# A change to a kernel

A Trainium2 kernel in Tile for eight cores. Each change is traced through the code before it is run; then its result is given, and at the end why.

## The inputs

From the reference program:

~~~python
kernel_name = 'mk_early_fusion_d1_tok_img1024_r4_171921'
~~~

The reference program's inputs, by name, type and shape, before any split over the cores:

~~~text
x: bfloat16 [16, 3, 112, 112]
txt: bfloat16 [16, 77, 256]
L0_tok_W: bfloat16 [256, 768]
L0_tok_b: bfloat16 [256]
L0_attn_W_attn: bfloat16 [3072, 256]
L0_attn_b_attn: bfloat16 [3072]
L0_attn_W_proj: bfloat16 [256, 1024]
L0_attn_b_proj: bfloat16 [256]
L0_ffn_in_proj_w: bfloat16 [4, 768, 256]
L0_ffn_in_proj_b: bfloat16 [4, 768]
L0_ffn_out_proj_w: bfloat16 [4, 256, 256]
L0_ffn_out_proj_b: bfloat16 [4, 256]
L0_ffn_ln1_w: bfloat16 [4, 256]
L0_ffn_ln1_b: bfloat16 [4, 256]
L0_ffn_lin1_w: bfloat16 [4, 1024, 256]
L0_ffn_lin1_b: bfloat16 [4, 1024]
L0_ffn_lin2_w: bfloat16 [4, 256, 1024]
L0_ffn_lin2_b: bfloat16 [4, 256]
L0_ffn_ln2_w: bfloat16 [4, 256]
L0_ffn_ln2_b: bfloat16 [4, 256]
L0_ffn_gate_w: bfloat16 [4, 256]
L0_ffn_gate_b: bfloat16 [4]
~~~

## The kernel

This version passes the check below. Parts that the changes do not touch are left out, as marked.

~~~python
from concourse import mybir
import concourse.bass as bass
BF = mybir.dt.bfloat16
F32 = mybir.dt.float32
U32 = mybir.dt.uint32
ACT = mybir.ActivationFunctionType
OP = mybir.AluOpType
ET = mybir.EngineType
T = 126
EPS = 1e-5
GROUP = [list(range(8))]
PAIRS = ("core_a", "core_b")
# ... lines 13 to 30 left out
def O(**c):
    return ("op", list(c.items()), False)
def N(**c):
    return ("op", list(c.items()), True)
class Cost(float):
    cols = None
def pe(cols, n=1, dyn=0):
    c = Cost(max(cols / 1950.0, n * 0.03, dyn * 0.107))
    c.cols = cols
    return c
class Proc:
    def __init__(self, gen, prio, t):
        self.gen, self.prio, self.ready, self.pend, self.eng, self.req = gen, prio, t, t, None, None
class Sched:
    def __init__(self, banks, filler):
        self.t = {e: 0.0 for e in "PAVG"}
        self.t["P"] = 0.8
# ... lines 48 to 54 stand in the diff
        self.procs.append(p)
        self.step(p, None)
    def step(self, p, val):
        while True:
            try:
                r = p.gen.send(val)
            except StopIteration:
                self.procs.remove(p)
# ... lines 63 to 69 stand in the diff
            elif r[0] == "set":
                r[1].t = max(p.ready, p.pend)
            elif r[0] == "add":
                self.add(r[1], p.prio if len(r) < 3 else r[2], max(p.ready, p.pend))
            else:
                p.req = r
                return
    def start(self, p):
        r = p.req
# ... lines 79 to 85 stand in the diff
            s = max(self.t[e], p.ready + lat)
            if best is None or s + c < best[0] + best[1]:
                best = (s, c, e)
        return best
    def run(self):
        while self.procs:
            cand = [(self.start(p), p) for p in self.procs]
            cand = [(s, p) for s, p in cand if s is not None]
            assert cand, "nothing can run"
            lo = min(s[0] for s, _ in cand)
            s, p = min((x for x in cand if x[0][0] <= lo + 0.06), key=lambda x: (x[1].prio, x[0][0]))
            if s[1]:
                s, p = min((x for x in cand if x[0][1] and x[0][2] == s[2] and x[0][0] < s[0] + 0.5 * s[1]
                            and (x[1] is p or x[1].prio < p.prio - 0.3)), key=lambda x: (x[1].prio, x[0][0]))
            r = p.req
            if r[0] == "wait":
# ... lines 102 to 108 stand in the diff
                if s[2] == "P":
                    while s[0] - self.t["P"] > 0.3:
                        self.recent = [x for x in self.recent if x[0] > self.t["P"] - 3.4]
                        if sum(x[1] for x in self.recent) < 6000:
                            self.filler()
                            self.recent.append((self.t["P"], 512))
                            self.t["P"] += 0.27
                        else:
                            self.t["P"] += 0.1
                    self.recent = [x for x in self.recent if x[0] > self.t["P"] - 3.4]
                    if self.warm and sum(x[1] for x in self.recent) < 3300:
                        self.filler()
                        self.recent.append((self.t["P"], 512))
# ... lines 122 to 124 left out
                    self.recent.append((s[0], s[1] * 1200 if c is None else c))
# ... lines 126 to 128 left out
                if r[2]:
                    p.pend = max(p.pend, end)
                else:
                    p.ready = end
                self.step(p, s[2])
class K:
    def __init__(self, tc, ins, outs):
        self.tc, self.nc, self.ins, self.out = tc, tc.nc, ins, outs[0]
    def loads(self):
        nc, sb, ins = self.nc, self.sb, self.ins
# ... lines 139 to 186 left out
    def consts(self):
        nc, sb = self.nc, self.sb
        g, v = nc.gpsimd, nc.vector
        def tile(shape, dt, name):
            t = sb.tile(shape, dt, name=name)
            setattr(self, name, t)
            return t
# ... lines 194 to 257 left out
        g.memset(res[96:128], 0.0)
        for n in ("x", "h2", "acc"):
            tile([T, 2, 256], F32, n)
        tile([T, 96], F32, "rz")
        tile([T, 8], F32, "es")
        tile([128, 2, 2, T], BF, "x2T")
        tile([128, 2, 2, T], BF, "hT")
        tile([128, 8, 2, 2, T], BF, "qk_")
        tile([128, 2, 2, 147], BF, "xT")
        tile([128, 6, 256], BF, "wT")
        tile([128, 4, 1024], BF, "wa")
        tile([128, 8, 512], BF, "wa2")
# ... lines 270 to 276 stand in the diff
        elif e == "V":
            self.nc.vector.tensor_copy(out=out, in_=in_)
        else:
            self.nc.gpsimd.tensor_copy(out=out, in_=in_)
    def mul(self, *a, **k):
        self.nc.tensor.matmul(*a, **k)
    def tr(self, out, in_):
        n = in_.partition_size()
        self.nc.tensor.transpose(out, in_, self.idb[0:n, 0:n])
    def sel(self, r, n):
        return self.idb[:, r:r + n].unsqueeze(2).to_broadcast([128, n, T])
    def wblock(self, blocks, out, ev):
        n = len(blocks)
        yield ("bank", 1)
        pt = self.mm((128, 1024), BF)
        for i in range(0, n, 4):
            yield O(P=pe(128, 1) * min(4, n - i))
            for j in range(i, min(n, i + 4)):
# ... lines 295 to 301 stand in the diff
        sh = self.sh[idx]
        n = len(order) * 128
        every = self.wa2 if name == "a" else self.sb.tile([128, 8, n], BF, name=f"w_{name}")
        if name != "a":
            setattr(self, "w" + name, every[:].rearrange("p r f -> p (r f)"))
        yield ("wait", self.dma["s" + name])
        mine = sh[:].rearrange("p a b -> p (a b)")
        yield from self.wblock([sh[:, b, :] for b in order], mine, Event())
        with tc.collective(replica_groups=GROUP, shared_outs=[every[:]], sems=1, stream=name) as cc:
            (recv,) = cc.sems
            cc.remote_dma_broadcast_einops(every[:], mine, remote_sem=recv, repeat="R p f -> S p R f")
            cc.wait_inc(recv, 16, acquire=[every[:]])
# ... lines 314 to 316 left out
    def image(self):
# ... lines 318 to 320 left out
        for h in range(2):
            e = yield N(A=0.85, V=0.55)
            self.cp(e, xB[:, h].rearrange("j w (p i) -> j w p i", i=16),
                    self.xA[:, h * 8:h * 8 + 8, :].rearrange("j p (w i) -> j w p i", i=16))
        yield ("join",)
        yield ("bank", 1)
        px = self.mm((128, 2, 7, 42), BF)
        yield O(P=0.5)
        for h in range(2):
            for w in range(7):
                self.tr(px[:, h, w, :], xB[:, h, w, :])
        for h, e in enumerate("AV"):
# ... lines 333 to 339 stand in the diff
        ph = self.mm((98, 256))
        yield O(P=pe(7 * 256))
        for i in range(6):
            self.mul(ph[:], lhsT=self.xT[:, i % 2].rearrange("p b j -> p (b j)")[:, i // 2::3], rhs=self.wT[:, i, :],
                     start=(i == 0), stop=False)
        self.mul(ph[:], lhsT=self.esel[:, 0, 0:98], rhs=self.rows1[:, 0:256], start=False, stop=True)
        xn = sb.tile([98, 256], BF, name="xni")
        yield from self.norm(ph[:], xn[:])
        self.hi = sb.tile([98, 256], BF, name="hi")
# ... lines 349 to 355 stand in the diff
        yield O(P=0.12)
        for k in range(2):
# ... lines 358 to 364 stand in the diff
        yield ("wait", self.dma["txt"])
        mv = w.tile([77, 2, 2], F32, name="mvt", bufs=1)
        for b in range(2):
            st = w.tile([T, 6], F32, name="st")
            yield O(V=0.35)
            nc.vector.bn_stats(out=st[0:77], in_=self.txt[:, b, :])
            yield O(V=0.08)
            nc.vector.bn_aggr(out=mv[:, b, :], in_=st[0:77])
        rs = w.tile([77, 2], F32, name="rst", bufs=1)
        yield O(A=0.19)
        nc.scalar.activation(out=rs[:], in_=mv[:, :, 1], func=ACT.Ln, bias=self.eps[0:77, :])
        yield O(A=0.1)
        nc.scalar.activation(out=rs[:], in_=rs[:], func=ACT.Exp, scale=-0.5)
        xn = sb.tile([77, 2, 256], BF, name="xnt")
        yield ("bank", 1)
        pt = self.mm((128, 2, 2, 78), BF)
        for b in range(2):
            yield O(V=0.28)
            nc.vector.tensor_scalar(out=xn[:, b, :], in0=self.txt[:, b, :], scalar1=mv[:, b, 0:1], scalar2=rs[:, b:b + 1],
                                    op0=OP.subtract, op1=OP.mult)
        yield O(P=0.2)
        for b in range(2):
            for k in range(2):
# ... lines 388 to 394 stand in the diff
        n = src.partition_size()
        st = w.tile([T, 6], F32, name="st")
        yield O(V=cost)
        nc.vector.bn_stats(out=st[0:n], in_=src)
        mv = w.tile([T, 2], F32, name="mv")
        yield O(V=0.08)
        nc.vector.bn_aggr(out=mv[0:n], in_=st[0:n])
        rs = w.tile([T, 1], F32, name="rs")
        yield O(A=0.19)
        nc.scalar.activation(out=rs[0:n], in_=mv[0:n, 1:2], func=ACT.Ln, bias=self.eps[0:n, :])
        yield O(A=0.1)
        nc.scalar.activation(out=rs[0:n], in_=rs[0:n], func=ACT.Exp, scale=-0.5)
        return mv[0:n], rs[0:n]
    def norm(self, src, dst):
        mv, rs = yield from self.stats(src)
        yield O(V=0.45)
        self.nc.vector.tensor_scalar(out=dst, in0=src, scalar1=mv[:, 0:1], scalar2=rs, op0=OP.subtract, op1=OP.mult)
    def tables(self):
        nc = self.nc
        yield ("wait", self.dma["g"])
        yield ("bank", 1)
        pg = self.mm((128, 8), BF)
        yield O(P=0.1)
        for k in range(2):
# ... lines 419 to 425 stand in the diff
        nc = self.nc
        for n in ("hT", "tT", f"wa{c // 2}"):
            yield ("wait", self.ev[n])
        yield ("bank", 1)
        pq = self.mm((128, 2, 2 * T))
        for i in range(2):
            biased = i == 0 or c == 0
            yield O(P=pe(252 * (2 + biased)))
            if biased:
                self.mul(pq[:, i, :], lhsT=self.bt[:], rhs=self.idb[:, i * 8 + c:i * 8 + c + 1].to_broadcast([128, 2 * T]),
                         start=True, stop=False)
            for k in range(2):
                o = ((c % 2 * 2 + i) * 2 + k) * 128
                self.mul(pq[:, i, :], lhsT=self.wa[:, c // 2, o:o + 128], rhs=self.hT[:, k].rearrange("p b t -> p (b t)"),
# ... lines 440 to 446 stand in the diff
            yield ("wait", self.ev[n])
        yield ("bank", 1)
        pv = self.mm((T, 512))
        yield O(P=pe(1536))
        o = half * 512
        self.mul(pv[:], lhsT=self.esel[:, 0, :], rhs=self.rows1[:, 512 + o:1024 + o], start=True, stop=False)
        for k in range(2):
            self.mul(pv[:], lhsT=self.hT[:, k, b, :], rhs=self.wa2[:, half * 4:half * 4 + 4, k * 128:k * 128 + 128],
# ... lines 455 to 461 stand in the diff
        yield ("wait", self.ev["qk0"])
        yield ("bank", 1)
        pb = self.mm((T, 2, T))
        yield O(P=0.2)
        self.mul(pb[:, 0, :], lhsT=self.qk_[0:64, 0, 0, b, :], rhs=self.qk_[0:64, 0, 1, b, :], start=True, stop=True)
        s0 = w.tile([T, T], F32, name="s0", bufs=2)
        yield O(V=0.2)
        nc.vector.scalar_tensor_tensor(out=s0[:], in0=pb[:, 0, :], scalar=0.0, in1=self.sl[:], op0=OP.max, op1=OP.mult)
        yield O(P=0.28)
        self.mul(pb[:, 1, :], lhsT=self.tri[:], rhs=s0[:], start=True, stop=True)
        ff = pb[:, 1, :]
        wk = w.tile([T, T], F32, name="wk", bufs=2)
        yield O(V=0.2)
        nc.vector.scalar_tensor_tensor(out=wk[:], in0=ff, scalar=-1.0, in1=self.neg[:], op0=OP.mult, op1=OP.add)
        ec = w.tile([T, T], F32, name="ec", bufs=2)
        yield N(A=0.3)
        nc.scalar.activation(out=ec[:], in_=ff, func=ACT.Exp, scale=-1.0)
        nff = sb.tile([T, T], F32, name=f"nff{b}")
# ... lines 480 to 486 stand in the diff
            nc.vector.max(out=m8[:], in_=wk[:])
            yield O(V=0.2)
            nc.vector.match_replace(out=wk[:], in_to_replace=m8[:], in_values=wk[:], imm_value=-3e38)
        keep = sb.tile([T, T], F32, name=f"keep{b}")
        yield O(V=0.2)
        nc.vector.scalar_tensor_tensor(out=keep[:], in0=wk[:], scalar=-2e38, in1=self.dg[:], op0=OP.is_lt, op1=OP.max)
        m = w.tile([T, T], BF, name="m", bufs=2)
        yield O(V=0.2)
        nc.vector.tensor_tensor(out=m[:], in0=keep[:], in1=ec[:], op=OP.mult)
        self.nff[b] = (nff, keep)
        yield ("bank", 1)
        pt = self.mm((T, T), BF)
        yield O(P=0.08)
        self.tr(pt[:], m[:])
# ... lines 501 to 507 stand in the diff
        for c in range(4):
            yield ("wait", self.ev[f"qk{g * 4 + c}"])
        pT = self.pT[b][:, g]
        if self.safe:
            for r in range(2):
                rr = slice(r * 64, r * 64 + 64)
                yield from self.safe_p(pT[:, r], [(self.qk_[rr, g * 4 + c, 0, b, :], self.qk_[rr, g * 4 + c, 1, b, :])
                                                  for c in range(4)], 0.125, self.nff[b][0])
            yield ("set", self.ev[f"p{b}{g}"])
            return
        yield ("bank", 2)
        s = [self.mm((T, 4, T)) for _ in range(2)]
        yield O(P=idle(0.55, 504))
        for c in range(4):
            for r in range(2):
                rr = slice(r * 64, r * 64 + 64)
                self.mul(s[r][:, c, :], lhsT=self.qk_[rr, g * 4 + c, 1, b, :], rhs=self.qk_[rr, g * 4 + c, 0, b, :],
                         start=True, stop=True)
        for r in range(2):
            yield N(A=0.57)
# ... lines 528 to 534 stand in the diff
        yield O(V=0.6)
        v = pT.rearrange("k r c q -> k (r c) q")
        nc.vector.tensor_tensor(out=v, in0=v, in1=self.mT[b][:].unsqueeze(1).to_broadcast([T, 8, T]), op=OP.mult)
        yield ("set", self.ev[f"p{b}{g}"])
    def safe_p(self, out, qk, scale, bias):
# ... lines 540 to 545 stand in the diff
        t = w.tile([T, 4, T], F32, name="sf_t", bufs=1)
        mx = w.tile([T, 4], F32, name="sf_m", bufs=1)
        yield O(V=0.6)
        nc.vector.tensor_scalar(out=t[:], in0=s[:], scalar1=scale, scalar2=None, op0=OP.mult)
        if bias is not None:
            yield O(V=0.6)
            nc.vector.tensor_tensor(out=t[:], in0=t[:], in1=bias[:].unsqueeze(1).to_broadcast([T, 4, T]), op=OP.add)
        yield O(V=0.6)
        nc.vector.reduce_max(out=mx[:], in_=t[:], axis=mybir.AxisListType.X)
        yield O(V=0.6)
        nc.vector.tensor_tensor(out=t[:], in0=t[:], in1=mx[:].unsqueeze(2).to_broadcast([T, 4, T]), op=OP.subtract)
# ... lines 557 to 569 stand in the diff
        yn = w.tile([T, 16, 64], BF, name="yn", bufs=2)
        for half in range(2):
            yield ("wait", self.ev[f"v{b}{half}"])
        done = [Event() for _ in range(4)]
        def scale(h0, n, py):
            rz = self.rz[:, b * 16 + h0:b * 16 + h0 + n]
            yield O(V=0.09)
            nc.vector.reciprocal(out=rz, in_=py[:, :, 64])
# ... lines 578 to 584 stand in the diff
            yield ("bank", 1)
            py = self.mm((T, n, 65))
            yield O(P=pe(65 * n, 2 * n))
            for i in range(n):
                h = h0 + i
                self.mul(py[:, i, :], lhsT=pT[:, h // 8, h % 2, h % 8 // 2, :], rhs=self.vA[:, b, h, :], start=True, stop=True)
            yield ("add", scale(h0, n, py))
        for d in done:
            yield ("wait", d)
        yield ("set", self.ev[f"y{b}"])
        ynf = yn[:].rearrange("q h d -> q (h d)")
        yT = w.tile([128, 8, T], BF, name="yT", bufs=2)
        yield ("bank", 3)
        pt = [self.mm((128, 4, T), BF) for _ in range(2)]
        po = self.mm((T, 256))
        yield N(P=pe(768))
        self.mul(po[:], lhsT=self.esel[:, 0, :], rhs=self.rows1[:, 256:512], start=True, stop=False)
        self.mul(po[:], lhsT=self.shift[:], rhs=self.txt[:, b, :], start=False, stop=False)
        self.mul(po[:], lhsT=self.shI[:, b, :], rhs=self.hi[:], start=False, stop=False)
        yield O(P=pe(1024))
        for c in range(8):
            self.tr(pt[c // 4][:, c % 4, :], ynf[:, c * 128:c * 128 + 128])
        for i, e in enumerate("VA"):
# ... lines 608 to 614 stand in the diff
            self.mul(po[:], lhsT=yT[:, c, :], rhs=self.wa2[:, c, 256:512], start=False, stop=(c == 7))
        yield ("set", self.ev[f"po{b}"])
        h2 = self.h2[:, b, :]
        yield from self.norm(po[:], self.x[:, b, :])
        yield ("add", self.gate(b), 1)
# ... lines 620 to 626 stand in the diff
        e = yield O(A=0.27, V=0.2)
        self.cp(e, xb[:], self.x[:, b, :])
        yield ("bank", 1)
        pt = self.mm((128, 2, T), BF)
        yield O(P=0.15)
        for k in range(2):
# ... lines 633 to 639 stand in the diff
        yield ("bank", 1)
        ps = self.mm((128, 16))
        yield O(P=idle(0.5))
        for k in range(2):
            self.mul(ps[:, k:k + 1], lhsT=self.x[:, b, k * 128:k * 128 + 128], rhs=self.colf[0:T, :], start=True, stop=True)
        xm = w.tile([128, 2], F32, name="xm", bufs=2)
        yield O(V=0.08)
        nc.vector.tensor_scalar(out=xm[:], in0=ps[:, 0:2], scalar1=1.0 / T, scalar2=None, op0=OP.mult)
        yield O(P=idle(0.4))
        for k in range(2):
            self.mul(ps[0:1, 4:8], lhsT=xm[:, k:k + 1], rhs=self.gT[:, k * 4:k * 4 + 4], start=(k == 0), stop=(k == 1))
        lg = w.tile([1, 8], F32, name="lg", bufs=2)
        nc.gpsimd.memset(lg[:, 4:8], -1e30)
        yield O(V=0.08)
        nc.vector.tensor_tensor(out=lg[:, 0:4], in0=ps[0:1, 4:8], in1=self.gbf[:], op=OP.add)
        mx = w.tile([1, 8], F32, name="mx", bufs=2)
        ix = self.ix[b]
        yield O(V=0.16)
        nc.vector.max_with_indices(out_max=mx[:], out_indices=ix[:], in_=lg[:])
        yield ("add", self.gatew(b, mx, ps))
        self.S.warm = not self.safe
        yield O(P=idle(1.9))
# ... lines 662 to 670 left out
    def gatew(self, b, mx, ps):
        nc, sb, w = self.nc, self.sb, self.work
        ng = w.tile([1, 1], F32, name="ng", bufs=2)
        yield O(V=0.08)
        nc.vector.tensor_scalar(out=ng[:], in0=mx[:, 0:1], scalar1=-1.0, scalar2=None, op0=OP.mult)
        ge = w.tile([1, 4], F32, name="ge", bufs=2)
        gs = w.tile([1, 1], F32, name="gs", bufs=2)
        yield O(A=0.3)
        nc.scalar.activation(out=ge[:], in_=mx[:, 0:4], func=ACT.Exp, bias=ng[:], accum_out=gs[:])
        yield O(V=0.08)
        nc.vector.reciprocal(out=gs[:], in_=gs[:])
        yield O(V=0.14)
        nc.vector.tensor_scalar(out=ge[:, 0:2], in0=ge[:, 0:2], scalar1=gs[:], scalar2=None, op0=OP.mult)
        yield O(P=idle(0.45))
        self.mul(ps[:, 8:10], lhsT=self.onesf[:], rhs=ge[:, 0:2], start=True, stop=True)
# ... lines 686 to 692 stand in the diff
            nc.vector.tensor_scalar(out=gl[:, s, :], in0=self.esel[:, 3, :], scalar1=gv[:, s:s + 1], scalar2=None, op0=OP.mult)
        yield ("wait", self.ev[f"e{b}"])
        yield ("bank", 1)
        pa = self.mm((T, 256))
        yield O(P=0.45)
        for s in range(2):
            self.mul(pa[:], lhsT=gl[:, s, :], rhs=self.erows[:, bass.ds(self.exp_of[b][s] * 256, 256)], start=(s == 0), stop=(s == 1))
# ... lines 700 to 706 stand in the diff
        yield ("wait", self.ev[f"x2T{b}"])
        yield ("wait", self.ev[f"e{b}"])
        e = self.exp_of[b][slot]
        base = e * 2048
        xT = self.x2T[:, b]
        tab = self.etab[:].rearrange("p e f -> p (e f)")[:, bass.ds(e * 128, 128)]
        row = self.erows[:, bass.ds(e * 256, 256)]
        yield ("bank", 2)
        pq = self.mm((128, 512))
        pk = self.mm((128, 512))
        pqv = pq[:, 0:2 * T].rearrange("p (c t) -> p c t", c=2)
        pkv = pk[:, 0:2 * T].rearrange("p (c t) -> p c t", c=2)
        def proj(dst, m):
# ... lines 720 to 723 left out
        yield O(P=pe(504, 4, 4))
        for m in (2, 3):
            proj(pkv[:, m - 2, :], m)
        yield O(P=pe(756, 5, 5))
        self.mul(pqv, lhsT=tab, rhs=self.sel(0, 2), start=True, stop=True)
        for m in (0, 1):
            proj(pqv[:, m, :], m)
        self.mul(pq[:, 256:268], lhsT=tab, rhs=self.idb[:, 8:20], start=True, stop=True)
        qm = w.tile([128, 2, 2, T], BF, name="qm", bufs=3)
        kT = w.tile([128, 2, T], BF, name="kf", bufs=3)
        nw = self.nw[b * 2 + slot] = w.tile([128, 12], F32, name="nw")
        yield ("add", self.keys(b, slot, kT, pk, pkv, row, base), 10 + b * 2 + slot)
        eng = yield O(A=0.72, V=0.78)
        for p in range(2):
            if eng == "A":
                nc.scalar.activation(out=qm[:, p], in_=pqv, func=ACT.Identity, scale=self.par[:, p:p + 1])
            else:
                nc.vector.tensor_scalar(out=qm[:, p], in0=pqv, scalar1=self.par[:, p:p + 1], scalar2=None, op0=OP.mult)
        yield ("wait", self.ev[f"k{b * 2 + slot}"])
# ... lines 743 to 749 stand in the diff
            if self.safe:
                for r in (half * 2, half * 2 + 1):
                    rr = slice(r * 32, r * 32 + 32)
                    yield from self.safe_p(pT[:, r], [(qm[rr, i % 2, i // 2, :], kT[rr, i // 2, :]) for i in range(4)], 0.25, None)
                yield ("set", self.ev[f"f{b * 2 + slot}{half}"])
                continue
            yield ("bank", 2)
            s = [self.mm((T, 4, T)) for _ in range(2)]
            yield O(P=idle(0.36, 252))
            for c in range(2):
                for r in range(2):
                    rr = slice((half * 2 + r) * 32, (half * 2 + r) * 32 + 32)
                    self.mul(s[r][:, c * 2:c * 2 + 2, :], lhsT=kT[rr, c, :], rhs=qm[rr, :, c, :], start=True, stop=True)
# ... lines 763 to 767 left out
        yield ("bank", 1)
        po = self.mm((T, 16, 17))
        yield O(P=0.9)
        for r in range(4):
            for c in range(2):
                for p in range(2):
                    h = c * 8 + r * 2 + p
                    self.mul(po[:, h, :], lhsT=pT[:, r, c * 2 + p, :], rhs=v[:, h, :], start=True, stop=True)
        i0 = 32 + (b * 2 + slot) * 16
        rz = self.rz[:, i0:i0 + 16]
        yield O(V=0.1)
        nc.vector.reciprocal(out=rz, in_=po[:, :, 16])
        yield ("set", self.ev[f"z{b * 2 + slot}"])
# ... lines 781 to 787 stand in the diff
        yield O(P=0.25)
        for k in range(2):
            self.tr(pt[:, k, :], onf[:, k * 128:k * 128 + 128])
# ... lines 791 to 797 stand in the diff
        self.mul(pr[:], lhsT=self.esel[:, 0, :], rhs=row, start=True, stop=False)
        for k in range(2):
            self.mul(pr[:, k * 128:k * 128 + 128], lhsT=xT[:, k, :], rhs=self.idb[:], start=False, stop=False)
        for k in range(2):
            self.mul(pr[:], lhsT=oT[:, k, :], rhs=self.wi[:, bass.ds(base + k * 1024 + 768, 256)], start=False, stop=(k == 1))
# ... lines 803 to 809 stand in the diff
        yield O(P=0.25)
        for k in range(2):
            self.tr(p1[:, k, :], n1[:, k * 128:k * 128 + 128])
        x1 = w.tile([128, 2, T], BF, name="x1", bufs=3)
        nw = self.nw[b * 2 + slot]
        eng = yield O(V=0.52, A=0.69)
        for k in range(2):
            if eng == "A":
                nc.scalar.activation(out=x1[:, k, :], in_=p1[:, k, :], func=ACT.Identity, scale=nw[:, 8 + k:9 + k],
                                     bias=nw[:, 10 + k:11 + k])
# ... lines 820 to 826 stand in the diff
        own = self.own[b * 2 + slot]
        yield ("wait", self.ev[f"w{b * 2 + slot}"])
        for half in range(2):
            yield ("bank", 1)
            pf = self.mm((128, 4, T))
            for j in range(4):
                yield O(P=pe(2 * T, 2))
                for k in range(2):
                    o = half * 1024 + k * 512 + j * 128
                    self.mul(pf[:, j, :], lhsT=own[:, o:o + 128], rhs=x1[:, k, :], start=(k == 0), stop=(k == 1))
            yield ("add", self.relu(f, half, pf, b * 2 + slot))
        yield ("bank", 1)
        p2 = self.mm((T, 256))
        yield O(P=pe(512, 3, 1))
        self.mul(p2[:], lhsT=self.esel[:, 1, :], rhs=row, start=True, stop=False)
        for k in range(2):
            self.mul(p2[:, k * 128:k * 128 + 128], lhsT=x1[:, k, :], rhs=self.idb[:], start=False, stop=False)
        for half in range(2):
            yield ("wait", self.ev[f"r{b * 2 + slot}{half}"])
            yield O(P=pe(1024, 4))
            for c in range(half * 4, half * 4 + 4):
                self.mul(p2[:], lhsT=f[:, c, :], rhs=own[:, 2048 + c * 256:2304 + c * 256], start=False, stop=(c == 7))
        st = w.tile([T, 6], F32, name="st")
        yield O(V=0.34)
        nc.vector.bn_stats(out=st[:], in_=p2[:])
        mv = w.tile([T, 2], F32, name="mv")
        yield O(V=0.08)
# ... lines 854 to 861 left out
            yield ("set", rt)
        t = w.tile([T, 256], F32, name="t", bufs=2)
        def scale():
            yield ("wait", tt)
            yield ("wait", rt)
            yield ("wait", self.ev[f"a{b}" if slot else f"acc{b}"])
            dst = self.res[0:T, b, :] if slot else self.acc[:, b, :]
            yield O(V=0.4)
            nc.vector.scalar_tensor_tensor(out=dst, in0=t[:], scalar=rs[:], in1=self.acc[:, b, :], op0=OP.mult, op1=OP.add)
            if not slot:
                yield ("set", self.ev[f"a{b}"])
        yield ("add", root())
# ... lines 874 to 880 stand in the diff
        pl = self.mm((T, 256))
        yield O(P=pe(256, 1, 1))
        self.mul(pl[:], lhsT=self.esel[:, 4, :], rhs=row, start=True, stop=True)
        gate = self.gv[b][0:T, slot:slot + 1]
        eng = yield O(A=0.4, V=0.35)
        if eng == "A":
# ... lines 887 to 898 stand in the diff
        nw = self.nw[i]
        eng = yield O(A=1.0, V=1.03)
        for j in range(4):
            c = half * 4 + j
            if eng == "A":
# ... lines 904 to 910 stand in the diff
        i = b * 2 + slot
        pv = pk[0:T, 256:512]
        eng = yield O(A=0.27, V=0.33)
        self.cp(eng, kT[:], pkv)
        yield ("set", self.ev[f"k{i}"])
        yield O(P=pe(768, 3, 3))
        self.mul(pv, lhsT=self.esel[:, 2, :], rhs=row, start=True, stop=False)
        for k in range(2):
            self.mul(pv, lhsT=xT[:, k, :], rhs=self.wi[:, bass.ds(base + 1024 + k * 384 + 128, 256)], start=False, stop=(k == 1))
# ... lines 920 to 926 stand in the diff
        self.dma = {k: Event(t) for k, t in dict(x=2.5, wt=3.9, txt=3.4, w0=4.7, w1=7.3, sa=8.5, si=9.3, sl1=10.2, sl2=11.0,
                                                 g=13.0, wa=15.0).items()}
        names = ["hT", "tT", "wtA", "wtB", "wv"] + [f"wa{i}" for i in range(4)] + [f"qk{i}" for i in range(8)]
        names += [f"{a}{b}" for a in ("v0", "v1", "m", "p0", "p1", "x2T", "e", "acc", "a", "po", "y", "h2") for b in range(2)]
        names += [f"{a}{i}" for a in ("fv", "w", "z", "o", "k") for i in range(4)]
        names += [f"{a}{i}{h}" for a in "fr" for i in range(4) for h in range(2)]
        self.ev = {n: Event() for n in names}
        self.nff, self.mT, self.exp_of, self.nw = {}, {}, {}, {}
        self.ix = [self.sb.tile([1, 8], U32, name=f"ix{b}") for b in range(2)]
        self.gv = [self.sb.tile([128, 2], F32, name=f"gv{b}") for b in range(2)]
        self.safe = False
        self.pT = [self.work.tile([T, 2, 2, 4, T], BF, name="pT") for _ in range(2)]
        dummy = self.pw.tile([128, 512], F32, name="warm")
        def filler():
            self.mul(dummy[:], lhsT=self.wz[:, 0:128], rhs=self.wz[:], start=True, stop=True)
# ... lines 942 to 947 stand in the diff
            yield from gen
        S.add(self.image(), 0)
        S.add(self.text(), 0.2)
        wt = [self.wtok[:, i % 2, i // 2 * 128:i // 2 * 128 + 128] for i in range(12)]
        wT = self.wT[:].rearrange("p a b -> p (a b)")
        S.add(after("wt", self.wblock(wt[0:8], wT[:, 0:1024], self.ev["wtA"])), 0)
        S.add(after("wt", self.wblock(wt[8:12], wT[:, 1024:1536], self.ev["wtB"])), 0)
        for g in range(4):
            blk = [self.raw[:, i * 8 + c, k * 128:k * 128 + 128] for c in (2 * g, 2 * g + 1) for i in range(2) for k in range(2)]
            S.add(after("w0" if g == 0 else "w1", self.wblock(blk, self.wa[:, g, :], self.ev[f"wa{g}"])), 2 + g * 0.1)
        S.add(self.tables(), 7)
        for i, (order, name) in enumerate(([[0, 1, 2, 3], "a"], ([0, 2, 4, 1, 3, 5, 6, 7], "i"),
                                           ([0, 2, 4, 6, 1, 3, 5, 7], "l1"), ([0, 4, 1, 5, 2, 6, 3, 7], "l2"))):
            S.add(self.share(i, order, name), 1.5 + i * 0.1)
        S.add(self.qk(0), 1)
        for b in range(2):
            S.add(self.mask(b), 1.1 + b * 0.1)
        for c in range(1, 8):
            S.add(self.qk(c), 3)
        for b in range(2):
            for half in range(2):
                S.add(self.values(b, half), 5 + b * 0.1)
        S.add(self.guard(), 9)
        self.layers(S)
        self.est = dict(S.t)
        print("EST", self.est, sorted((round(e.t, 1), n) for n, e in self.ev.items()))
    def layers(self, S):
        for b in range(2):
            for g in range(2):
                S.add(self.scores(b, g), 4 + b + g * 0.1)
            S.add(self.attn(b), 3 + b * 0.5)
        for i in range(4):
            if self.safe:
                S.run()
            S.add(self.expert(i // 2, i % 2), 10 + i)
        S.run()
    def guard(self):
# ... lines 985 to 995 left out
                nc.vector.tensor_scalar(out=ok[:, c0:c0 + n], in0=src, scalar1=hi, scalar2=None, op0=OP.is_le)
        for i in range(4):
            yield ("wait", self.ev[f"z{i}"])
        yield from inside(self.rz[:, 0:32], 0, 32, 1e-16, 1e13)
        yield from inside(self.es[:], 96, 8, None, 1e13)
        yield from inside(self.rz[:, 32:96], 32, 64, 1e-30, 1e26)
        for i in range(4):
            yield ("wait", self.ev[f"o{i}"])
        yield ("bank", 1)
        pk = self.mm((1, 104))
        yield O(P=0.25)
        self.mul(pk[:], lhsT=self.colf[0:T, :], rhs=ok[:], start=True, stop=True)
# ... lines 1008 to 1014 stand in the diff
        yield O(P=idle(1.4))
        self.fine = nc.values_load(cnti[0:1, 0:1], min_val=0, max_val=T * 104,
                                   skip_runtime_bounds_check_because="a count of T * 104 comparisons")
    def fallback(self):
        nc = self.nc
        self.safe = True
        for e in self.ev.values():
            e.t = 0.0
        for n in [f"{a}{b}" for a in ("p0", "p1", "x2T", "e", "acc", "a", "po", "y", "h2") for b in range(2)] + \
                [f"{a}{i}" for a in ("fv", "w", "z", "o", "k") for i in range(4)] + \
                [f"{a}{i}{h}" for a in "fr" for i in range(4) for h in range(2)]:
            self.ev[n].t = None
        for b in range(2):
            nff, keep = self.nff[b]
            nc.vector.tensor_tensor(out=keep[:], in0=keep[:], in1=self.cz[:], op=OP.mult)
            nc.vector.tensor_tensor(out=nff[:], in0=nff[:], in1=keep[:], op=OP.mult)
# ... lines 1031 to 1041 stand in the diff
                self.loads()
                self.body()
                with tc.If(self.fine < T * 104, preferred_fallthrough_block=False):
                    self.fallback()
            every = self.raw[:].rearrange("p m d -> p (m d)")[:, 0:4096].rearrange("p (b r d) -> p b r d", b=2, r=8)
            ov = self.out.rearrange("(r b) t d -> t b r d", b=2)
            for b in range(2):
                ev = every[:, b]
                with tc.collective(replica_groups=GROUP, shared_outs=[ev], sems=1, stream=f"out{b}") as cc:
                    (recv,) = cc.sems
                    cc.remote_dma_broadcast_einops(ev, self.res[:, b, :], remote_sem=recv, repeat="R p f -> S p R f")
                    cc.wait_inc(recv, 16, acquire=[ev])
                (nc.scalar if b else nc.sync).dma_start(out=ov[:, b], in_=ev[0:T])
def kernel(tc, ins, outs):
    K(tc, ins, outs).run()
~~~

## The check

Each version is built for the chip and then run in the instruction-level simulator with its race detector on. The run must end, and the outputs must be finite and agree with the reference within bounds. A version can fail by a data race, a semaphore race, a deadlock, NaN or inf, wrong values, a read of memory that it has not written, or a refusal by the build. The simulator fills memory that was never written with NaN and refuses most reads of bytes that still belong to an earlier tile. Tile gives a tile its slot at its first write; tiles of one tag take their slots in the order in which the code first writes them, while other ready work may be reordered; a deadlock over slots is found when the kernel is built.

## Change 1, to the kernel above

~~~diff
--- before.py
+++ after.py
@@ -48,7 +48,8 @@
         self.filler = filler
         self.recent = []
         self.warm = False
-        self.free = [0.0] * banks
+        self.free = [(0.0, i) for i in range(banks)]
+        self.granted, self.held = [], {}
         self.procs = []
     def add(self, gen, prio=0, t=0.0):
         p = Proc(gen, prio, t)
@@ -63,7 +64,7 @@
                 return
             val = None
             if r[0] == "free":
-                self.free += [max(p.ready, p.pend)] * r[1]
+                self.free += [(max(p.ready, p.pend), x if isinstance(x, int) else self.held.pop(id(x))) for x in r[1:]]
                 self.free.sort()
             elif r[0] == "join":
                 p.ready = max(p.ready, p.pend)
@@ -79,7 +80,7 @@
         if r[0] == "wait":
             return None if r[1].t is None else (max(p.ready, r[1].t), 0, None)
         if r[0] == "bank":
-            return None if len(self.free) < r[1] else (max(p.ready, self.free[r[1] - 1]), 0, None)
+            return None if len(self.free) < r[1] else (max(p.ready, self.free[r[1] - 1][0]), 0, None)
         best = None
         for e, c in r[1]:
             lat = 0.0 if p.eng is None else 0.25 if p.eng == "P" and e != "P" else 0.02 if p.eng == e == "P" else 0.14
@@ -102,7 +103,8 @@
                 p.ready = s[0]
                 self.step(p, None)
             elif r[0] == "bank":
-                p.ready = max(p.ready, self.free[r[1] - 1])
+                p.ready = max(p.ready, self.free[r[1] - 1][0])
+                self.granted = [x[1] for x in self.free[:r[1]]]
                 del self.free[:r[1]]
                 self.step(p, None)
             else:
@@ -270,7 +272,11 @@
         tile([128, 8], F32, "gT")
         tile([1, 4], F32, "gbf")
     def mm(self, shape=(128, 512), dt=F32):
-        return self.ps.tile(list(shape), dt, name="mm", tag="mm")
+        bank = self.S.granted.pop(0)
+        t = self.ps.tile(list(shape), dt, name="mm", tag=f"mm{bank}")
+        self.S.held[id(t)] = bank
+        self.keepalive.append(t)
+        return t
     def cp(self, e, out, in_):
         if e == "A":
             self.nc.scalar.copy(out=out, in_=in_)
@@ -295,7 +301,7 @@
                 self.tr(pt[:, j * 128:j * 128 + 128], blocks[j])
         e = yield O(V=0.6 * n / 8, A=0.9 * n / 8)
         self.cp(e, out, pt[:, 0:n * 128])
-        yield ("free", 1)
+        yield ("free", pt)
         yield ("set", ev)
     def share(self, idx, order, name):
         nc, tc = self.nc, self.tc
@@ -333,7 +339,7 @@
             yield N(**{e: 0.33})
             self.cp(e, self.xT[:, h].rearrange("p b (g w) -> p b g w", w=7), px[:, h].rearrange("p w (b g) -> p b g w", b=2))
         yield ("join",)
-        yield ("free", 1)
+        yield ("free", px)
         for n in ("wtA", "wtB"):
             yield ("wait", self.ev[n])
         yield ("bank", 1)
@@ -349,7 +355,7 @@
         def keep():
             yield O(A=0.28)
             nc.scalar.copy(out=self.hi[:], in_=ph[:])
-            yield ("free", 1)
+            yield ("free", ph)
         yield ("add", keep(), 8)
         yield ("bank", 1)
         pt = self.mm((128, 2, 98), BF)
@@ -358,7 +364,7 @@
             self.tr(pt[:, k, :], xn[:, k * 128:k * 128 + 128])
         e = yield O(V=0.22, A=0.22)
         self.cp(e, self.hT[:, :, :, 0:49], pt[:].rearrange("p k (b n) -> p k b n", b=2))
-        yield ("free", 1)
+        yield ("free", pt)
         yield ("set", self.ev["hT"])
     def text(self):
         nc, sb, w = self.nc, self.sb, self.work
@@ -388,7 +394,7 @@
                 self.tr(pt[:, k, b, 0:77], xn[:, b, k * 128:k * 128 + 128])
         e = yield O(V=0.3, A=0.33)
         self.cp(e, self.hT[:, :, :, 49:T], pt[:, :, :, 0:77])
-        yield ("free", 1)
+        yield ("free", pt)
         yield ("set", self.ev["tT"])
     def stats(self, src, cost=0.34):
         nc, w = self.nc, self.work
@@ -419,7 +425,7 @@
             self.tr(pg[:, k * 4:k * 4 + 4], self.gw[:, k * 128:k * 128 + 128])
         yield O(V=0.08)
         nc.vector.tensor_copy(out=self.gT[:], in_=pg[:])
-        yield ("free", 1)
+        yield ("free", pg)
         yield O(V=0.08)
         nc.vector.tensor_copy(out=self.gbf[:], in_=self.gb[:])
     def qk(self, c):
@@ -440,7 +446,7 @@
                          start=(k == 0 and not biased), stop=(k == 1))
         e = yield O(A=0.48, V=0.6)
         self.cp(e, self.qk_[:, c].rearrange("p i b t -> p i (b t)"), pq[:])
-        yield ("free", 1)
+        yield ("free", pq)
         yield ("set", self.ev[f"qk{c}"])
     def values(self, b, half):
         for n in ("hT", "tT", "wv"):
@@ -455,7 +461,7 @@
                      start=False, stop=(k == 1))
         e = yield O(V=0.6, A=0.48)
         self.cp(e, self.vA[:, b, half * 8:half * 8 + 8, 0:64], pv[:].rearrange("p (h d) -> p h d", d=64))
-        yield ("free", 1)
+        yield ("free", pv)
         yield ("set", self.ev[f"v{b}{half}"])
     def mask(self, b):
         nc, sb, w = self.nc, self.sb, self.work
@@ -480,7 +486,7 @@
         yield N(A=0.16)
         nc.scalar.activation(out=nff[:], in_=ff, func=ACT.Copy, scale=-1.0)
         nc.gpsimd.tensor_tensor(out=ec[:], in0=ec[:], in1=self.cz[:], op=OP.mult)
-        yield ("free", 1)
+        yield ("free", pb)
         m8 = w.tile([T, 8], F32, name="m8", bufs=2)
         for r in range(6):
             yield O(V=0.2)
@@ -501,7 +507,7 @@
         mT = self.mT[b] = sb.tile([T, T], BF, name=f"mT{b}")
         e = yield O(V=0.13, A=0.16)
         self.cp(e, mT[:], pt[:])
-        yield ("free", 1)
+        yield ("free", pt)
         yield ("set", self.ev[f"m{b}"])
     def scores(self, b, g):
         nc = self.nc
@@ -528,7 +534,7 @@
             i = b * 4 + g * 2 + r
             nc.scalar.activation(out=pT[:, r], in_=s[r][:], func=ACT.Exp, scale=0.125, accum_out=self.es[:, i:i + 1])
         yield ("join",)
-        yield ("free", 2)
+        yield ("free", *s)
         yield ("wait", self.ev[f"m{b}"])
         if b:
             yield ("wait", self.ev["y0"])
@@ -540,6 +546,8 @@
         nc, w = self.nc, self.work
         yield ("bank", 5)
         s = self.mm((T, 4, T))
+        pt = self.mm((T, 4, 128), BF)
+        spare = list(self.S.granted)
         yield O(P=0.4)
         for i, (q, k) in enumerate(qk):
             self.mul(s[:, i, :], lhsT=q, rhs=k, start=True, stop=True)
@@ -557,13 +565,12 @@
         p = w.tile([T, 4, T], BF, name="sf_p", bufs=1)
         yield O(A=0.5)
         nc.scalar.activation(out=p[:], in_=t[:], func=ACT.Exp)
-        pt = self.mm((T, 4, 128), BF)
         yield O(P=0.4)
         for i in range(4):
             self.tr(pt[:, i, 0:T], p[:, i, :])
         yield O(V=0.4)
         nc.vector.tensor_copy(out=out, in_=pt[:, :, 0:T])
-        yield ("free", 5)
+        yield ("free", s, pt, *spare)
     def attn(self, b):
         nc, w = self.nc, self.work
         pT = self.pT[b]
@@ -578,7 +585,7 @@
             yield O(V=0.34)
             nc.vector.tensor_tensor(out=yn[:, h0:h0 + n, :], in0=py[:, :, 0:64],
                                     in1=rz.unsqueeze(2).to_broadcast([T, n, 64]), op=OP.mult)
-            yield ("free", 1)
+            yield ("free", py)
             yield ("set", done[h0 // 4])
         for h0, n in ((0, 4), (4, 4), (8, 4), (12, 4)):
             yield ("wait", self.ev[f"p{b}{h0 // 8}"])
@@ -608,7 +615,7 @@
             yield N(**{e: 0.33 if e == "V" else 0.48})
             self.cp(e, yT[:, i * 4:i * 4 + 4], pt[i][:])
         yield ("join",)
-        yield ("free", 2)
+        yield ("free", *pt)
         for c in range(8):
             if c % 4 == 0:
                 yield O(P=pe(4 * 256))
@@ -620,7 +627,7 @@
         def keep():
             yield O(A=0.28)
             nc.scalar.copy(out=h2, in_=po[:])
-            yield ("free", 1)
+            yield ("free", po)
             yield ("set", self.ev[f"h2{b}"])
         yield ("add", keep(), 8)
         xb = w.tile([T, 256], BF, name="xb", bufs=2)
@@ -633,7 +640,7 @@
             self.tr(pt[:, k, :], xb[:, k * 128:k * 128 + 128])
         e = yield O(A=0.27, V=0.2)
         self.cp(e, self.x2T[:, b], pt[:])
-        yield ("free", 1)
+        yield ("free", pt)
         yield ("set", self.ev[f"x2T{b}"])
     def gate(self, b):
         nc, sb, w = self.nc, self.sb, self.work
@@ -686,7 +693,7 @@
         gv = self.gv[b]
         yield O(V=0.08)
         nc.vector.tensor_copy(out=gv[:], in_=ps[:, 8:10])
-        yield ("free", 1)
+        yield ("free", ps)
         gl = w.tile([128, 2, T], BF, name="gl", bufs=2)
         for s in range(2):
             yield O(V=0.2)
@@ -700,7 +707,7 @@
         yield ("wait", self.ev[f"h2{b}"])
         yield O(V=0.38)
         nc.vector.tensor_tensor(out=self.acc[:, b, :], in0=pa[:], in1=self.h2[:, b, :], op=OP.add)
-        yield ("free", 1)
+        yield ("free", pa)
         yield ("set", self.ev[f"acc{b}"])
     def expert(self, b, slot):
         nc, sb, w = self.nc, self.sb, self.work
@@ -743,7 +750,7 @@
         def cols():
             yield O(**{eng: 0.1})
             self.cp(eng, nw[:], pq[:, 256:268])
-            yield ("free", 1)
+            yield ("free", pq)
         yield ("add", cols(), 14)
         pT = w.tile([T, 4, 4, T], BF, name="pT")
         for half in range(2):
@@ -781,7 +788,7 @@
         on = w.tile([T, 16, 16], BF, name="on", bufs=3)
         yield O(V=0.36)
         nc.vector.tensor_tensor(out=on[:], in0=po[:, :, 0:16], in1=rz.unsqueeze(2).to_broadcast([T, 16, 16]), op=OP.mult)
-        yield ("free", 1)
+        yield ("free", po)
         yield ("bank", 1)
         pt = self.mm((128, 2, T), BF)
         onf = on[:].rearrange("q h d -> q (h d)")
@@ -791,7 +798,7 @@
         oT = w.tile([128, 2, T], BF, name="oT", bufs=3)
         eng = yield O(A=0.27, V=0.25)
         self.cp(eng, oT[:], pt[:])
-        yield ("free", 1)
+        yield ("free", pt)
         yield ("bank", 1)
         pr = self.mm((T, 256))
         yield O(P=pe(1024, 5, 3))
@@ -803,7 +810,7 @@
         yield ("set", self.ev[f"o{b * 2 + slot}"])
         n1 = w.tile([T, 256], BF, name="n1", bufs=3)
         yield from self.norm(pr[:], n1[:])
-        yield ("free", 1)
+        yield ("free", pr)
         yield ("bank", 1)
         pt = self.mm((128, 512), BF)
         p1 = pt[:, 0:2 * T].rearrange("p (k t) -> p k t", k=2)
@@ -820,7 +827,7 @@
             else:
                 nc.vector.tensor_scalar(out=x1[:, k, :], in0=p1[:, k, :], scalar1=nw[:, 8 + k:9 + k], scalar2=nw[:, 10 + k:11 + k],
                                         op0=OP.mult, op1=OP.add)
-        yield ("free", 1)
+        yield ("free", pt)
         lw = w.tile([T, 256], F32, name="lw", bufs=2)
         yield ("add", self.lnw(lw, row, b, slot))
         f = w.tile([128, 8, T], BF, name="f", bufs=3)
@@ -874,7 +881,7 @@
         yield ("add", scale())
         yield O(V=0.42)
         nc.vector.scalar_tensor_tensor(out=t[:], in0=p2[:], scalar=mv[:, 0:1], in1=lw[:], op0=OP.subtract, op1=OP.mult)
-        yield ("free", 1)
+        yield ("free", p2)
         yield ("set", tt)
     def lnw(self, lw, row, b, slot):
         yield ("bank", 1)
@@ -887,12 +894,12 @@
             self.nc.scalar.activation(out=lw[:], in_=pl[:], func=ACT.Identity, scale=gate)
         else:
             self.nc.vector.tensor_scalar(out=lw[:], in0=pl[:], scalar1=gate, scalar2=None, op0=OP.mult)
-        yield ("free", 1)
+        yield ("free", pl)
     def exps(self, pT, half, s, i):
         for r in range(2):
             yield N(A=0.48)
             self.nc.scalar.activation(out=pT[:, half * 2 + r], in_=s[r][:], func=ACT.Exp, scale=0.25)
-        yield ("free", 2)
+        yield ("free", *s)
         yield ("set", self.ev[f"f{i}{half}"])
     def relu(self, f, half, pf, i):
         nc = self.nc
@@ -904,7 +911,7 @@
                 nc.scalar.activation(out=f[:, c, :], in_=pf[:, j, :], func=ACT.Relu, bias=nw[:, c:c + 1])
             else:
                 nc.vector.tensor_scalar(out=f[:, c, :], in0=pf[:, j, :], scalar1=nw[:, c:c + 1], scalar2=0.0, op0=OP.add, op1=OP.max)
-        yield ("free", 1)
+        yield ("free", pf)
         yield ("set", self.ev[f"r{i}{half}"])
     def keys(self, b, slot, kT, pk, pkv, row, base):
         xT = self.x2T[:, b]
@@ -920,7 +927,7 @@
         v = self.vF[:, i]
         eng = yield O(V=0.35, A=0.28)
         self.cp(eng, v[:, :, 0:16], pv.rearrange("k (h d) -> k h d", d=16))
-        yield ("free", 1)
+        yield ("free", pk)
         yield ("set", self.ev[f"fv{i}"])
     def body(self):
         sb = self.sb
@@ -942,6 +949,7 @@
         flat = [self.raw[:].rearrange("p m d -> p (m d)"), self.wa[:].rearrange("p g d -> p (g d)"),
                 self.sb.tile([128, 4096], BF, name="own2")[:], self.sb.tile([128, 4096], BF, name="own3")[:]]
         self.own = [flat[0], flat[1], flat[2], flat[3]]
+        self.keepalive = []
         S = self.S = Sched(7, filler)
         def after(d, gen):
             yield ("wait", self.dma[d])
@@ -1008,7 +1016,7 @@
         cnt = sb.tile([1, 1], F32, name="cnt")
         yield O(V=0.2)
         nc.vector.reduce_sum(out=cnt[:], in_=pk[:], axis=mybir.AxisListType.X)
-        yield ("free", 1)
+        yield ("free", pk)
         cnti = sb.tile([1, 1], U32, name="cnti")
         yield O(V=0.08)
         nc.vector.tensor_copy(out=cnti[:], in_=cnt[:])
@@ -1031,11 +1039,12 @@
             nc.vector.tensor_scalar(out=keep[:], in0=keep[:], scalar1=-1.0, scalar2=1e30, op0=OP.add, op1=OP.mult)
             nc.vector.tensor_tensor(out=nff[:], in0=nff[:], in1=keep[:], op=OP.add)
         self.pT = [self.work.tile([T, 2, 2, 4, T], BF, name="pT") for _ in range(2)]
-        self.layers(Sched(7, lambda: None))
+        self.S = Sched(7, lambda: None)
+        self.layers(self.S)
     def run(self):
         nc, tc = self.nc, self.tc
         with tc.sbuf_pool(name="sb", bufs=1) as sb, tc.sbuf_pool(name="work", bufs=4) as work, \
-                tc.psum_pool(name="ps", bufs=7) as ps, tc.psum_pool(name="pw", bufs=1) as pw:
+                tc.psum_pool(name="ps", bufs=1) as ps, tc.psum_pool(name="pw", bufs=1) as pw:
             self.sb, self.work, self.ps, self.pw = sb, work, ps, pw
             with tc.manual_schedule(engines={ET.PE, ET.DVE, ET.Activation}):
                 self.consts()
~~~

### Trace

1. Hunks.
 - `Sched.__init__`: `self.free` becomes (time, bank) pairs, and `granted` and `held` are new.
 - `step`: "free" now takes tiles or bank ints.
 - `start` and `run`: the time is read with `[0]`, and the granted bank numbers are recorded.
 - `mm`: the tag changes from "mm" to `mm{bank}`, with `held` and `keepalive`.
 - `wblock` to `values`: `free` names pt, px, ph, pt, pt, pg, pq, pv.
 - `mask`: pb, pt. `scores`: `*s`.
 - `safe_p`: both tiles are made up front, and three spare banks are returned as ints.
 - `attn` and its tail: py, `*pt`, po, pt. `gatew`: ps, pa.
 - `expert`: pq, po, pt, pr, pt, p2. `lnw`: pl. `exps`: `*s`. `relu`: pf. `keys`: pk. `guard`: pk.
 - `body`: `keepalive` is set before `Sched`.
 - `fallback`: `self.S` is replaced.
 - `run`: pool "ps" goes from bufs=7 to bufs=1.

2. Space. Seven tags mm0..mm6 with one slot each give 7 banks, and "warm" in `pw` gives 1, so 8 of 8 are used as before. The largest tiles are (128,1024) BF = 2048 bytes, (128,512) F32 = 2048 bytes and (128,2,252) F32 = 2016 bytes. Each fits one 2 KiB bank, so no tag grows past a bank.

3. Can `granted` be empty or stolen when `mm` pops it? The bank branch sets `self.granted = [x[1] for x in self.free[:r[1]]]` and then calls `self.step(p, None)`. That resumes the same generator directly. Grants occur only in `run`, never inside `step`, and a nested "add" only drives a new generator to its first request.
 - First trip: `yield ("bank", 1)` in `image`, free = (0.0,0)..(0.0,6), granted [0], and `px = self.mm(...)` pops 0.
 - Middle: `yield ("bank", 3)` in `attn`, then two pt and one po, three pops.
 - `expert`: bank 2, then pq and pk, and again bank 2 for the two `s`.
 - `safe_p`: bank 5, two pops, then `spare = list(self.S.granted)` copies the remaining three before another grant can overwrite the list.
 Apart from these three spare banks, pops equal grants at every printed site.

4. Does each bank return exactly once, and could an old `("free", 1)` survive? Such a survivor would be taken as bank number 1 and put a duplicate in the list. Pairing the printed grants with frees:
 - `wblock` pt; `image` px, ph (in `keep`), pt; `text` pt; `tables` pg; `qk` pq; `values` pv; `mask` pb, pt; `scores` `*s`.
 - `attn`: four py in `scale`, `*pt`, po in `keep`, the last pt.
 - `gate` ps is freed in `gatew`; pa there too.
 - `expert`: pq in `cols`, pk in `keys`, s in `exps`, po, pt, pr, pt, pf in `relu`, p2.
 - `lnw` pl; `guard` pk; `safe_p` 2 tiles + 3 ints = 5.
 Every printed grant has a printed, converted free, so an omitted line has no bank left to return. The call that starts `exps` lies in omitted lines 763 to 767; its body is printed and converted.

5. Do the deferred closures free the tile they mean? `keep` in `image` names ph, and ph is not rebound. `keep` in `attn` names po, which is not rebound either, while pt is rebound from a list to a tile only after `yield ("free", *pt)`. `cols` names pq, and `expert` never assigns pq again. `scale(h0, n, py)` gets py as an argument, and `exps` and `relu` get `s` and `pf` likewise. Where views are used, the base is freed: `keys` frees pk rather than its slice pv, and `expert` frees pt rather than its rearranged p1. A view would have missed in `held.pop(id(x))`. Ids cannot be reused, because `self.keepalive.append(t)` holds each tile.

6. With one slot per tag, can a new tile on bank k be written while the old one is live, or wait on it for ever? A "free" is yielded only after the generator has emitted the last reader: in `qk`, `self.cp(...)` then `yield ("free", pq)`; in `mask`, the last PSUM reader is the `nff` activation, and the gpsimd instruction that follows touches only ec and cz. Only then can another grant return k and a later write be emitted. So within a tag each tile's last access precedes the next tile's first write in code order. Waiting points backwards only, and with PE, DVE and Activation in `manual_schedule` no cycle can form. Tile orders the reuse between engines itself, so the reuse is not left to queue order.

7. `safe_p`: pt is now created before the exp, but its first write is still `self.tr(pt[:, i, 0:T], ...)`. Its bank stays out of `self.free` until the final yield, so no other tile of that tag is written in between. The reader takes `pt[:, :, 0:T]`, exactly the columns transposed. The spare banks hold no tile.

8. Does the emission order move? The free times are the same `max(p.ready, p.pend)`; sorting pairs sorts by time, and the bank breaks ties only among equal times. The count test and `free[r[1] - 1][0]` give the old values. The instruction order is therefore unchanged, and only bank placement differs.

9. Accumulation. The Trainium skill's PSUM page says that a first matmul of a group clears written bits over the whole bank on the quadrants it writes. Could two tiles share a bank now? No: a bank number is either in `free` or in `held`/`spare`. Groups within one tile, such as the regions of pq or ps, keep their old matmul order and flags.

10. `fallback`: `self.S = Sched(7, ...)` is needed, since `mm` reads `self.S.granted`, and it is set before `self.layers(self.S)`. The main `S.run()` loops `while self.procs`, so every body tile has been freed by then. `self.S.warm = not self.safe` now writes False to the new scheduler, whose warm is already False. `safe_p` asks for 5 of 7 as before, so the availability counts match the passing version.

11. `self.S` and `keepalive` exist only from `body` on. A call of `mm` in `loads` or `consts` would fail; parts of those are omitted, and the printed lines of both show none. In `body`, `keepalive` and `S` precede the first `S.add`, and `dummy` comes from `self.pw.tile`, outside `mm`.

12. Weighing. No fault appeared. The riskiest new access is the first write into a one-slot tag whose earlier tile was read by another engine. It is closed by each `yield ("free", tile)` standing after the last reader, with `granted` naming only returned banks. The forecast is a pass; the remaining doubt lies in omitted lines.

Verdict before the run: it passes the check (chance of passing: 88 in 100).

### Result

The version passed the check.

## Why change 1 passed

A near version deadlocked:

~~~text
concourse.bass_interp.DeadlockException: Deadlock detected!
Tile sf_t_1504 (needed by I-1513, InstTensorScalarPtr from kernel.py::556) is waiting for a slot of tag 'sf_t' (without tag= or offset=, a tile's tag is its name) of pool 'work' (bufs=1); all of that tag's slots are held by sf_t_1498.
If the tiles on a line above must be live at the same time, raise bufs= for their tag or give some of them another tag.
Core 0, ins I-1514, InstTensorTensor from kernel.py::559 deadlocked waiting for instruction I-1513, InstTensorScalarPtr from kernel.py::556 to start in instruction I-1514
[cut]
~~~

From that version to this one:

~~~diff
--- before.py
+++ after.py
@@ -65,5 +65,5 @@
             val = None
             if r[0] == "free":
-                self.free += [(max(p.ready, p.pend), self.held.pop(id(x))) for x in r[1:]]
+                self.free += [(max(p.ready, p.pend), x if isinstance(x, int) else self.held.pop(id(x))) for x in r[1:]]
                 self.free.sort()
             elif r[0] == "join":
@@ -545,7 +545,8 @@
     def safe_p(self, out, qk, scale, bias):
         nc, w = self.nc, self.work
-        yield ("bank", 2)
+        yield ("bank", 5)
         s = self.mm((T, 4, T))
         pt = self.mm((T, 4, 128), BF)
+        spare = list(self.S.granted)
         yield O(P=0.4)
         for i, (q, k) in enumerate(qk):
@@ -570,5 +571,5 @@
         yield O(V=0.4)
         nc.vector.tensor_copy(out=out, in_=pt[:, :, 0:T])
-        yield ("free", s, pt)
+        yield ("free", s, pt, *spare)
     def attn(self, b):
         nc, w = self.nc, self.work
~~~

The rule comes from the code and the message. `safe_p` makes `sf_t`, `sf_m` and `sf_p` with `bufs=1`, so only one `safe_p` at a time may hold the slot of each. What ensures that is a count of banks: `yield ("bank", 5)` out of `Sched(7, ...)`. Two would need 10, so the second gets no grant until the first reaches `yield ("free", s, pt, *spare)`. Only two of the five banks hold tiles. `spare = list(self.S.granted)` keeps the numbers of the other three, which the grant took out of `self.free`, and the `isinstance(x, int)` branch returns them.

The near version asked for `("bank", 2)`. Three such requests fit in seven banks, and `layers` adds four `scores` generators before `S.run()`, so their steps could interleave. The message shows this: `sf_t_1504`, first written by I-1513, waits for the only slot, held by `sf_t_1498`. With DVE under `manual_schedule`, that write likely stands ahead of a Vector operation that the holder of `sf_t_1498` still needs. I-1514, a tensor_tensor, is likely the bias add, which only the calls from `scores` reach. The deadlock needs no input that takes the fallback, because the `If` block is emitted whatever the input and a deadlock over slots is found when the kernel is built.

The trace in hindsight. The forecast was right. Steps 4 and 6 closed the bank bookkeeping, and steps 3 and 4 saw that the three spare banks are kept in `spare` and returned. 

The trace missed what the reserve is for. Step 10 has "`safe_p` asks for 5 of 7 as before" and compares only counts; it does not note that 5 + 5 = 10 exceeds 7 and so serialises the `bufs=1` tags. Step 6 examined slots of the PSUM tags alone.

Step 11 rested partly on omitted parts of `loads` and `consts`, and step 4 left the call of `exps` in omitted lines. The pass settles both doubts for the simulator; it settles nothing about the chip.

To carry over. When a change rewrites how a scheduler grants and returns banks, check whether a request larger than the tiles it makes also keeps two generators from sharing single-slot tags, and whether the unused part is held to the end and returned.
